# A change to a kernel

A Trainium2 kernel in Tile for eight cores. Each change is traced through the code before it is run; then its result is given, and at the end why.

## The inputs

From the reference program:

~~~python
kernel_name = 'mk_flamingo_gated_d1_seqx_r8_37eb9a'
~~~

The reference program's inputs, by name, type and shape, before any split over the cores:

~~~text
x: bfloat16 [8, 100, 128]
ctx_512: bfloat16 [8, 1444, 64]
g_xattn: bfloat16 [1]
g_ffn: bfloat16 [1]
L0_xattn_Wq: bfloat16 [128, 1024]
L0_xattn_Wk: bfloat16 [64, 1024]
L0_xattn_Wv: bfloat16 [64, 1024]
L0_xattn_Wo: bfloat16 [1024, 128]
L0_xattn_bo: bfloat16 [128]
L0_ffn_w_gate: bfloat16 [352, 128]
L0_ffn_w_up: bfloat16 [352, 128]
L0_ffn_w_down: bfloat16 [128, 352]
~~~

## The kernel

This version passes the check below.

~~~python
import math
from concourse import bass, mybir
from concourse.masks import make_identity
F32 = mybir.dt.float32
BF16 = mybir.dt.bfloat16
F16 = mybir.dt.float16
I32 = mybir.dt.int32
ALU = mybir.AluOpType
ACT = mybir.ActivationFunctionType
AX = mybir.AxisListType
ET = mybir.EngineType
NB, N, D = 8, 100, 128
M, C = 1444, 64
MT, MR = 11, 36
IF = 352
IS = IF // 8
ALL = ("core_a", "core_b", "hbm")
def input_shard_spec():
    return {
        "x": (ALL, None, None),
        "ctx_512": (ALL, None, None),
        "L0_ffn_w_gate": (ALL, None),
        "L0_ffn_w_up": (ALL, None),
    }
def b3(ap):
    return ap.rearrange("p (b k) -> p b k", k=16)
def kernel(tc, ins, outs):
    nc = tc.nc
    out = outs[0]
    x, ctx = ins["x"], ins["ctx_512"]
    V, S, G, T = nc.vector, nc.scalar, nc.gpsimd, nc.tensor
    with (
        tc.sbuf_pool(name="cst", bufs=1) as cp,
        tc.sbuf_pool(name="wrk", bufs=2) as wp,
        tc.psum_pool(name="ps", bufs=1) as pp,
        tc.manual_schedule(engines={ET.PE, ET.DVE, ET.Activation, ET.Pool, ET.SP}),
    ):
        def sb(shape, dt, name):
            return cp.tile(shape, dt, name=name)
        def ms(shape, dt, name):
            return pp.tile(shape, dt, name=name, tag="ms", bufs=2)
        x_sb = sb([N, D], BF16, "x_sb")
        ctx_c = sb([128, MT, C], BF16, "ctx_c")
        wq = sb([128, 1024], BF16, "wq")
        wk = sb([64, 1024], BF16, "wk")
        wv = sb([64, 1024], BF16, "wv")
        wo = sb([128, 8, D], BF16, "wo")
        tl = sb([128, C + 1], BF16, "tl")
        wgu = sb([2 * IS, D], BF16, "wgu")
        wd = sb([128, IF], BF16, "wd")
        gb = sb([128, 2], BF16, "gb")
        bo = sb([N, D], BF16, "bo")
        warm = sb([128, 512], BF16, "warm")
        wkTz = sb([128, 8, 2, 2, C], BF16, "wkTz")
        wv_bd = sb([128, 8, 128], BF16, "wv_bd")
        ctxT = sb([128, 7, 128], BF16, "ctxT")
        ctxa = sb([128, MT, C + 1], BF16, "ctxa")
        NAT = 6
        ats = [sb([128, 832], BF16, f"at{k}") for k in range(NAT)]
        cst = sb([128, 3], F32, "cst")
        nc.sync.dma_start(out=x_sb[:], in_=x[0])
        S.dma_start(out=wq[:, 0:256], in_=ins["L0_xattn_Wq"][:, 0:256])
        S.preload_act_table_set("natural_log_exp_and_others")
        nc.sync.dma_start(out=wk[:, 0:256], in_=ins["L0_xattn_Wk"][:, 0:256])
        nc.sync.dma_start(out=ctx_c[:], in_=ctx[0, 0 : 128 * MT, :].rearrange("(p t) c -> p t c", t=MT))
        V.memset(warm[:], 0.0)
        V.memset(wkTz[:, 0:2], 0.0)
        V.memset(tl[:], 0.0)
        V.memset(tl[0:MR, C : C + 1], 1.0)
        V.memset(tl[64 : 64 + MR, C : C + 1], 1.0)
        V.memset(cst[:, 0:1], 1e-5)
        V.memset(cst[:, 1:2], math.log(1e12))
        nc.sync.dma_start(out=tl[0:MR, 0:C], in_=ctx[0, 128 * MT : M, :])
        nc.sync.dma_start(out=tl[64 : 64 + MR, 0:C], in_=ctx[0, 128 * MT : M, :])
        nc.sync.dma_start(out=wk[:, 256:1024], in_=ins["L0_xattn_Wk"][:, 256:1024])
        nc.sync.dma_start(out=wq[:, 256:1024], in_=ins["L0_xattn_Wq"][:, 256:1024])
        ident = sb([128, 128], BF16, "ident")
        make_identity(nc, ident[:])
        ident16 = sb([128, 128], F16, "ident16")
        G.tensor_copy(out=ident16[:], in_=ident[:])
        V.memset(ctxT[64:128, 5:7, :], 0.0)
        V.memset(wkTz[:, 2:8], 0.0)
        G.memset(ctxa[:, :, C : C + 1], 1.0)
        for k in range(NAT):
            G.memset(ats[k][:, 600:832], 0.0)
        G.tensor_copy(out=ctxa[:, :, 0:C], in_=ctx_c[:])
        nc.sync.dma_start(out=wv[:], in_=ins["L0_xattn_Wv"][:, :])
        nc.sync.dma_start(out=wo[:], in_=ins["L0_xattn_Wo"].rearrange("(p d) e -> d p e", d=128))
        nc.sync.dma_start(out=wd[:], in_=ins["L0_ffn_w_down"][:, :])
        nc.sync.dma_start(out=wgu[0:IS], in_=ins["L0_ffn_w_gate"][:, :])
        nc.sync.dma_start(out=wgu[IS : 2 * IS], in_=ins["L0_ffn_w_up"][:, :])
        G.dma_start(out=gb[:, 0:1], in_=ins["g_xattn"][:].partition_broadcast(128))
        G.dma_start(out=gb[:, 1:2], in_=ins["g_ffn"][:].partition_broadcast(128))
        G.dma_start(out=bo[:], in_=ins["L0_xattn_bo"][:].partition_broadcast(N))
        G.memset(wv_bd[:], 0.0)
        wps = pp.tile([128, 512], F32, name="wps", tag="sc", bufs=2)
        for _ in range(6):
            T.matmul(wps[:], warm[:, 0:128], warm[:], start=True, stop=True)
        def ln_stats(srcs, name):
            k = len(srcs)
            sts = wp.tile([N, 6 * k], F32, name=name + "_st")
            for j, a in enumerate(srcs):
                V.bn_stats(out=sts[:, 6 * j : 6 * j + 6], in_=a)
            mv = wp.tile([N, 2], F32, name=name + "_mv")
            V.bn_aggr(out=mv[:], in_=sts[:])
            ln = wp.tile([N, 1], F32, name=name + "_ln")
            S.activation(out=ln[:], in_=mv[:, 1:2], func=ACT.Ln, bias=cst[0:N, 0:1])
            return mv, ln
        qt = sb([128, 4, 400], F16, "qt")
        xlT = sb([128, N], F16, "xlT")
        st = {}
        vcopy, scopy = V.tensor_copy, S.copy
        mv1, ln1 = ln_stats([x_sb[:]], "l1")
        rstd1 = wp.tile([N, 1], F32, name="rstd1")
        S.activation(out=rstd1[:], in_=ln1[:], func=ACT.Exp, scale=-0.5)
        def wk_tr(p0, p1):
            t = ms([128, 8, C], BF16, "wktp")
            for p in range(p0, p1):
                T.transpose(t[:, p - p0, :], wk[:, 128 * p : 128 * p + 128], ident[0:64, 0:64])
            st["wkt"] = t
        def wk_ev(p0, p1, r, cpy):
            n = p1 - p0
            sl = slice(64 * r, 64 * r + 64)
            cpy(out=wkTz[sl, p0:p1, r], in_=st["wkt"][sl, 0:n, :].unsqueeze(2).to_broadcast([64, n, 2, C]))
        wk_tr(0, 2)
        wk_ev(0, 2, 0, scopy)
        wk_ev(0, 2, 1, scopy)
        xl = sb([N, D], F16, "xl")
        V.tensor_scalar(out=xl[:], in0=x_sb[:], scalar1=mv1[:, 0:1], scalar2=rstd1[:], op0=ALU.subtract, op1=ALU.mult)
        def fill(n):
            for _ in range(n):
                T.matmul(wps[:, 0:128], warm[:, 0:128], warm[:, 0:128], start=True, stop=True)
        fill(3)
        cpp = pp.tile([128, 5, 128], BF16, name="cpp", tag="sc", bufs=2)
        def ctx_tr(g0, g1):
            for g in range(g0, g1):
                T.transpose(cpp[:, g, :], ctx_c[:, 2 * g : 2 * g + 2, :].rearrange("p t c -> p (t c)"), ident[:])
        xlT_p = pp.tile([128, N], F16, name="xlT_p", tag="pv1", bufs=1)
        T.transpose(xlT_p[:], xl[:], ident16[0:N, 0:N])
        vcopy(out=xlT[:], in_=xlT_p[:])
        ctx_tr(0, 1)
        fill(2)
        scopy(out=ctxT[:, 0:1, :], in_=cpp[:, 0:1, :])
        qT0 = sb([128, 2, N], F16, "qT0")
        q0p = [pp.tile([128, N], F32, name=f"q0p{j}", tag=f"pv{j}", bufs=1) for j in range(2)]
        for j in range(2):
            T.matmul(q0p[j][:], wq[:, 128 * j : 128 * j + 128], xlT[:], start=True, stop=True)
            (vcopy, scopy)[j](out=qT0[:, j], in_=q0p[j][:])
        ctx_tr(1, 5)
        qp0 = [ms([128, 2, N], F32, f"qp0{j}") for j in range(2)]
        for j in range(2):
            for r in range(2):
                T.matmul(
                    qp0[j][:, r, :], wkTz[:, j, r].rearrange("p two c -> p (two c)"), qT0[:, j], start=True, stop=True
                )
            (vcopy, scopy)[j](out=qt[:, 0, 200 * j : 200 * j + 200], in_=qp0[j][:].rearrange("p h n -> p (h n)"))
        def ctx_rest():
            c2 = pp.tile([128, 2, 128], BF16, name="c2", tag="pv0", bufs=1)
            T.transpose(c2[0:64, 0, :], ctx_c[:, 10, :], ident[:])
            T.transpose(c2[0:64, 1, 0:MR], tl[0:MR, 0:C], ident[0:MR, 0:MR])
            vcopy(out=ctxT[:, 1:5, :], in_=cpp[:, 1:5, :])
            vcopy(out=ctxT[0:64, 5, :], in_=c2[0:64, 0, :])
            vcopy(out=ctxT[64:128, 5, 0:MR], in_=c2[0:64, 1, 0:MR])
            vcopy(out=ctxT[64:128, 6, 64 : 64 + MR], in_=c2[0:64, 1, 0:MR])
        ctx_rest()
        fill(4)
        def q_mm(q):
            t = ms([128, 2, N], F32, "qmp")
            for j in range(2):
                T.matmul(t[:, j, :], wq[:, 256 * q + 128 * j : 256 * q + 128 * j + 128], xlT[:], start=True, stop=True)
            st["qmp"] = t
        def q_ev(q):
            qT = wp.tile([128, 2, N], F16, name="qT")
            vcopy(out=qT[:], in_=st["qmp"][:])
            st["qT"] = qT
        def qt_mm(q):
            t = ms([128, 4, N], F32, "qtp")
            for h in range(4):
                T.matmul(
                    t[:, h, :], wkTz[:, 2 * q + h // 2, h % 2].rearrange("p two c -> p (two c)"), st["qT"][:, h // 2, :],
                    start=True, stop=True,
                )
            st["qtp"] = t
        def qt_ev(q):
            vcopy(out=qt[:, q, :], in_=st["qtp"][:].rearrange("p h n -> p (h n)"))
        NG = 6
        def score(i):
            q, g = divmod(i, NG)
            sc = pp.tile([128, 1024], F32, name="sc", tag="sc", bufs=2)
            T.matmul(sc[:, 112:512], ctxT[0:64, g, :], qt[0:64, q, :], start=True, stop=True)
            if g < 5:
                w = 400
                T.matmul(sc[:, 512:912], ctxT[64:128, g, :], qt[64:128, q, :], start=True, stop=True)
            else:
                w = 200
                T.matmul(sc[:, 512:712], ctxT[64:128, 5, :], qt[64:128, q, 0:200], start=True, stop=False)
                T.matmul(sc[:, 512:712], ctxT[64:128, 6, :], qt[64:128, q, 200:400], start=False, stop=True)
            S.activation(out=ats[i % NAT][:, 0 : 400 + w], in_=sc[:, 112 : 512 + w], func=ACT.Exp, scale=0.125)
        pv = {}
        def pvmm(i):
            q, g = divmod(i, NG)
            at = ats[i % NAT]
            if g == 0:
                pv[q] = [pp.tile([128, 4, C + 1], F32, name=f"pv{r}", tag=f"pv{r}", bufs=1) for r in range(2)]
            for u in range(2):
                t = 2 * g + u
                for h in range(4):
                    for r in range(2):
                        sl = slice(64 * r, 64 * r + 64)
                        if t < MT:
                            o = u * 400 + h * N
                            rhs = ctxa[sl, t, :]
                        else:
                            if h // 2 != r:
                                continue
                            o = 400 + (h % 2) * N
                            rhs = tl[sl, :]
                        T.matmul(
                            pv[q][r][:, h, :], at[sl, o : o + 128], rhs, start=t == 0 and h == 0, stop=t >= MT - 1,
                            skip_group_check=True,
                        )
        xacc = [sb([N, D + 1], F32, f"xacc{k}") for k in range(5)]
        wvo = sb([128, 8, D + 1], F16, "wvo")
        tg = sb([128, 2], F32, "tg")
        def fin_a(q, eng=None):
            sB = wp.tile([N, 4, C + 1], F32, name="sB")
            vcopy(out=sB[:], in_=pv[q][1][0:N])
            s = wp.tile([N, 4, C + 1], F32, name="s")
            V.tensor_tensor(out=s[:], in0=pv[q][0][0:N], in1=sB[:], op=ALU.add)
            rec = wp.tile([N, 4, 1], F32, name="rec")
            V.reciprocal(out=rec[:], in_=s[:, :, C : C + 1])
            on = wp.tile([N, 4, C], F16, name="on")
            (eng or G).tensor_tensor(out=on[:], in0=s[:, :, 0:C], in1=rec[:].to_broadcast([N, 4, C]), op=ALU.mult)
            st["on"] = on
        def fin_b(q):
            otp = ms([128, 2, N], F16, "otp")
            for j in range(2):
                T.transpose(otp[:, j, :], st["on"][:, 2 * j : 2 * j + 2].rearrange("p h c -> p (h c)"), ident16[0:N, 0:N])
            st["otp"] = otp
        def fin_be(q):
            ot = wp.tile([128, 2, N], F16, name="ot")
            vcopy(out=ot[:], in_=st["otp"][:])
            st["ot"] = ot
        def fin_c(q):
            acc = ms([N, D + 1], F32, "acc")
            for j in range(2):
                T.matmul(acc[:], st["ot"][:, j, :], wvo[:, 2 * q + j, :], start=j == 0, stop=j == 1)
            st["acc"] = acc
        def fin_ce(q):
            V.scalar_tensor_tensor(
                out=xacc[q + 1][:], in0=st["acc"][:], scalar=tg[0:N, 0:1], in1=xacc[q][:], op0=ALU.mult, op1=ALU.add
            )
        def dummy(n):
            t = pp.tile([128, 512], F32, name="dum", tag="sc", bufs=2)
            for _ in range(n):
                T.matmul(t[:], warm[:, 0:128], warm[:], start=True, stop=True)
        def fin_last():
            p0, p1 = pv[3]
            sB, s_, rec, on, ot = [], [], [], [], []
            otp = ms([128, 2, N], F16, "otp")
            acc = ms([N, D + 1], F32, "acc")
            for j in range(2):
                hs = slice(2 * j, 2 * j + 2)
                sB.append(wp.tile([N, 2, C + 1], F32, name=f"lsB{j}"))
                scopy(out=sB[j][:], in_=p1[0:N, hs])
            for j in range(2):
                hs = slice(2 * j, 2 * j + 2)
                s_.append(wp.tile([N, 2, C + 1], F32, name=f"ls{j}"))
                V.tensor_tensor(out=s_[j][:], in0=p0[0:N, hs], in1=sB[j][:], op=ALU.add)
            for j in range(2):
                rec.append(wp.tile([N, 2, 1], F32, name=f"lrec{j}"))
                V.reciprocal(out=rec[j][:], in_=s_[j][:, :, C : C + 1])
            for j in range(2):
                on.append(wp.tile([N, 2, C], F16, name=f"lon{j}"))
                V.tensor_tensor(out=on[j][:], in0=s_[j][:, :, 0:C], in1=rec[j][:].to_broadcast([N, 2, C]), op=ALU.mult)
            dummy(4)
            for j in range(2):
                T.transpose(otp[:, j, :], on[j][:].rearrange("p h c -> p (h c)"), ident16[0:N, 0:N])
            for j in range(2):
                ot.append(wp.tile([128, N], F16, name=f"lot{j}"))
                (scopy, vcopy)[j](out=ot[j][:], in_=otp[:, j, :])
                T.matmul(acc[:], ot[j][:], wvo[:, 6 + j, :], start=j == 0, stop=j == 1)
            for o in (slice(0, 64), slice(64, D + 1)):
                V.scalar_tensor_tensor(
                    out=xacc[4][:, o], in0=acc[:, o], scalar=tg[0:N, 0:1], in1=xacc[3][:, o], op0=ALU.mult, op1=ALU.add
                )
        def wv_tr():
            t = ms([128, 8, C], BF16, "wvtp")
            for p in range(8):
                T.transpose(t[:, p, :], wv[:, 128 * p : 128 * p + 128], ident[0:64, 0:64])
            st["wvt"] = t
        def wv_ev(r):
            sl = slice(64 * r, 64 * r + 64)
            vcopy(out=wv_bd[sl, :, C * r : C * r + C], in_=st["wvt"][sl])
        def wvo_mm(hf):
            t = ms([128, 4, D], F32, "wvp")
            for k in range(4):
                T.matmul(t[:, k, :], wv_bd[:, 4 * hf + k, :], wo[:, 4 * hf + k, :], start=True, stop=True)
            st["wvp"] = t
        def wvo_ev(hf):
            hs = slice(4 * hf, 4 * hf + 4)
            sm = wp.tile([128, 4, 1], F32, name="sm")
            V.tensor_reduce(out=sm[:, :, 0], in_=st["wvp"][:], axis=AX.X, op=ALU.add)
            V.scalar_tensor_tensor(
                out=wvo[:, hs, 0:D], in0=sm[:].to_broadcast([128, 4, D]), scalar=-1.0 / D, in1=st["wvp"][:],
                op0=ALU.mult, op1=ALU.add,
            )
            V.tensor_scalar(out=wvo[:, hs, D : D + 1], in0=sm[:], scalar1=1.0 / D, scalar2=None, op0=ALU.mult)
        def gates():
            e2, e3, e4 = (sb([128, 2], F32, f"e{k}") for k in (2, 3, 4))
            yield S.activation(out=e2[:], in_=gb[:], func=ACT.Exp, scale=2.0)
            yield V.tensor_scalar(out=e3[:], in0=e2[:], scalar1=1.0, scalar2=None, op0=ALU.add)
            yield V.reciprocal(out=e4[:], in_=e3[:])
            yield V.tensor_scalar(out=tg[:], in0=e4[:], scalar1=-2.0, scalar2=1.0, op0=ALU.mult, op1=ALU.add)
            xb = sb([N, D], F32, "xb")
            yield V.scalar_tensor_tensor(out=xb[:], in0=bo[:], scalar=tg[0:N, 0:1], in1=x_sb[:], op0=ALU.mult, op1=ALU.add)
            sx = sb([N, 6], F32, "sx")
            yield V.bn_stats(out=sx[:], in_=xb[:])
            mx = sb([N, 2], F32, "mx")
            yield V.bn_aggr(out=mx[:], in_=sx[:])
            G.tensor_copy(out=xacc[0][:, D : D + 1], in_=mx[:, 0:1])
            yield G.tensor_scalar(out=xacc[0][:, 0:D], in0=xb[:], scalar1=mx[:, 0:1], scalar2=None, op0=ALU.subtract)
        def e2m1(ex, v):
            return V.tensor_scalar(out=ex, in0=v.bitcast(I32), scalar1=0x7F800000, scalar2=None, op0=ALU.bitwise_and)
        def magic(mg, ex):
            return V.tensor_scalar(out=mg, in0=ex.bitcast(F32), scalar1=96.0, scalar2=96.0, op0=ALU.mult, op1=ALU.max)
        def wquant(src, rows, nblk, dst, nm):
            w = nblk * 16
            am, sc, rs, rt = (sb([128, nblk], F32, nm + k) for k in ("am", "sc", "rs", "rt"))
            xn = sb([128, w], F32, nm + "xn")
            ex = sb([128, w], I32, nm + "ex")
            mg, t, qq = (sb([128, w], BF16, nm + k) for k in ("_mg", "_t", "_qq"))
            R = slice(0, rows)
            yield V.tensor_reduce(out=am[R], in_=b3(src), axis=AX.X, op=ALU.max, apply_absolute_value=True)
            yield V.tensor_scalar(out=sc[R], in0=am[R], scalar1=1.0 / 6.0, scalar2=1e-12, op0=ALU.mult, op1=ALU.max)
            yield V.reciprocal(out=rs[R], in_=sc[R])
            yield V.tensor_scalar(out=rt[R], in0=rs[R], scalar1=1.0 - 2.0**-15, scalar2=None, op0=ALU.mult)
            yield G.tensor_tensor(out=b3(xn[R]), in0=b3(src), in1=rt[R].unsqueeze(2).to_broadcast([rows, nblk, 16]), op=ALU.mult)
            yield e2m1(ex[R], xn[R])
            yield magic(mg[R], ex[R])
            yield V.tensor_tensor(out=t[R], in0=xn[R], in1=mg[R], op=ALU.add)
            yield V.tensor_tensor(out=qq[R], in0=t[R], in1=mg[R], op=ALU.subtract)
            yield G.tensor_tensor(out=b3(dst), in0=b3(qq[R]), in1=sc[R].unsqueeze(2).to_broadcast([rows, nblk, 16]), op=ALU.mult)
        wguq = sb([2 * IS, D], F16, "wguq")
        wdq = sb([128, IF], BF16, "wdq")
        wguT = sb([128, 2 * IS], F16, "wguT")
        wall = sb([128, NB, 2 * IS], F16, "wall")
        wdT = sb([128, 4, D], BF16, "wdT")
        qg = wquant(wgu[:], 2 * IS, 8, wguq[:], "wg")
        qd = wquant(wd[:], 128, 22, wdq[:], "wd")
        CH = [(0, 96), (96, 80), (176, 96), (272, 80)]
        def wgu_tr():
            t = ms([128, 2 * IS], F16, "wgtp")
            T.transpose(t[:], wguq[:], ident16[0 : 2 * IS, 0 : 2 * IS])
            st["wgt"] = t
        def wgu_ev():
            vcopy(out=wguT[:], in_=st["wgt"][:])
        def wd_tr():
            t = ms([128, 4, D], BF16, "wdtp")
            for k, (o, w) in enumerate(CH):
                T.transpose(t[0:w, k, :], wdq[:, o : o + w], ident[:])
            st["wdt"] = t
        def wd_ev():
            t = st["wdt"]
            vcopy(out=wdT[0:96, 0:4:2], in_=t[0:96, 0:4:2])
            vcopy(out=wdT[0:80, 1:4:2], in_=t[0:80, 1:4:2])
        mine = sb([N, D], BF16, "mine")
        every = sb([N, NB, D], BF16, "every")
        with tc.collective(replica_groups=[list(range(8))], shared_outs=[wall[:], every[:]], sems=2) as cc:
            s_w, s_o = cc.sems
            inc = {}
            def wsend():
                inc["w"] = cc.remote_dma_broadcast_einops(wall[:], wguT[:], remote_sem=s_w, repeat="R p f -> S p R f")
                cc.wait_inc(s_w, inc["w"], acquire=[wall[:]])
            pre, post = {}, {}
            gt = gates()
            nx = lambda *gs: [lambda g=g: next(g) for g in gs]
            def at_pre(i, *fs):
                pre.setdefault(i, []).extend(fs)
            def at_post(i, *fs):
                post.setdefault(i, []).extend(fs)
            at_post(0, lambda: wk_tr(2, 8))
            at_pre(1, lambda: wk_ev(2, 8, 0, vcopy))
            at_post(1, lambda: q_mm(1))
            at_pre(2, lambda: q_ev(1), lambda: wk_ev(2, 8, 1, vcopy))
            at_pre(3, *nx(qg, gt))
            at_post(3, lambda: qt_mm(1), lambda: q_mm(2))
            at_pre(4, lambda: qt_ev(1), lambda: q_ev(2), *nx(qg, gt))
            at_pre(5, *nx(qg, gt, qd))
            at_post(5, wv_tr)
            at_pre(6, lambda: wv_ev(0), lambda: wv_ev(1), *nx(qg, qg, gt))
            at_post(6, lambda: qt_mm(2), lambda: q_mm(3))
            at_pre(7, lambda: qt_ev(2), lambda: q_ev(3), *nx(qd))
            at_pre(8, lambda: fin_a(0), *nx(qd, gt))
            at_pre(9, *nx(qg, qd, qd, gt, qg))
            at_post(9, lambda: qt_mm(3), lambda: wvo_mm(0))
            at_pre(10, lambda: qt_ev(3), *nx(qg, gt, qg, qg, gt))
            at_pre(11, lambda: wvo_ev(0))
            at_post(11, lambda: fin_b(0), lambda: wvo_mm(1))
            at_pre(12, lambda: fin_be(0), *nx(qd, qd))
            at_pre(13, lambda: wvo_ev(1))
            at_post(13, lambda: fin_c(0), wgu_tr)
            at_pre(14, wgu_ev, wsend, lambda: fin_ce(0), lambda: fin_a(1))
            at_pre(15, *nx(qd, qd))
            at_pre(16, *nx(qd))
            at_post(17, lambda: fin_b(1), wd_tr)
            at_pre(18, lambda: fin_be(1), wd_ev)
            at_post(18, lambda: fin_c(1))
            at_pre(19, lambda: fin_ce(1))
            at_pre(20, lambda: fin_a(2, V))
            at_post(21, lambda: fin_b(2))
            at_pre(22, lambda: fin_be(2))
            at_post(22, lambda: fin_c(2))
            at_pre(23, lambda: fin_ce(2))
            pend = []
            NI = 4 * NG
            for i in range(NI):
                score(i)
                pend.append(i)
                for f in pre.get(i, []):
                    f()
                n = 0
                while pend and n < 2:
                    lag = 3 if pend[0] % NG == 0 and pend[0] else 2
                    if i < pend[0] + lag:
                        break
                    pvmm(pend.pop(0))
                    n += 1
                for f in post.get(i, []):
                    f()
            for k in pend:
                pvmm(k)
            fin_last()
            xc = xacc[4]
            H2 = [slice(0, 64), slice(64, 128)]
            sq = sb([N, D], F32, "sq")
            ss = sb([N, 1], F32, "ss")
            S.activation(out=sq[:], in_=xc[:, 0:D], func=ACT.Square, accum_out=ss[:])
            ln2, r12, rstd2 = (sb([N, 1], F32, k) for k in ("ln2", "r12", "rstd2"))
            S.activation(out=ln2[:], in_=ss[:], func=ACT.Ln, scale=1.0 / D, bias=cst[0:N, 0:1])
            S.activation(out=r12[:], in_=ln2[:], func=ACT.Exp, scale=-0.5, bias=cst[0:N, 1:2])
            S.activation(out=rstd2[:], in_=ln2[:], func=ACT.Exp, scale=-0.5)
            S.preload_act_table_set("silu_and_others")
            x1 = sb([N, D], F32, "x1")
            G.tensor_scalar(out=x1[:], in0=xc[:, 0:D], scalar1=xc[:, D : D + 1], scalar2=None, op0=ALU.add)
            class Q:
                def __init__(z, src, dst, nblk, nm):
                    w = nblk * 16
                    z.src, z.dst = src, dst
                    z.am, z.sc, z.rs, z.s2 = (sb([N, nblk], F32, nm + k) for k in ("am", "sc", "rs", "s2"))
                    z.xn = sb([N, w], F32, nm + "xn")
                    z.ex = sb([N, w], I32, nm + "ex")
                    z.mg, z.t, z.q = (sb([N, w], BF16, nm + k) for k in ("_mg", "_t", "_qq"))
                    z.bc = lambda a: a.unsqueeze(2).to_broadcast([N, nblk, 16])
                    z.dsc = z.sc
                def red(z):
                    V.tensor_reduce(out=z.am[:], in_=b3(z.src), axis=AX.X, op=ALU.max, apply_absolute_value=True)
                def scl(z, clamp):
                    V.tensor_scalar(out=z.sc[:], in0=z.am[:], scalar1=1.0 / 6.0, scalar2=clamp, op0=ALU.mult, op1=ALU.max)
                def rcp(z):
                    V.reciprocal(out=z.rs[:], in_=z.sc[:])
                def rsc(z, r):
                    V.tensor_scalar(out=z.s2[:], in0=z.sc[:], scalar1=r, scalar2=None, op0=ALU.mult)
                    z.dsc = z.s2
                def nrm(z, e=V):
                    e.tensor_tensor(out=b3(z.xn[:]), in0=b3(z.src), in1=z.bc(z.rs[:]), op=ALU.mult)
                def exp2(z):
                    e2m1(z.ex[:], z.xn[:])
                def mag(z):
                    magic(z.mg[:], z.ex[:])
                def r1(z):
                    V.tensor_tensor(out=z.t[:], in0=z.xn[:], in1=z.mg[:], op=ALU.add)
                def r2(z):
                    V.tensor_tensor(out=z.q[:], in0=z.t[:], in1=z.mg[:], op=ALU.subtract)
                def out(z):
                    V.tensor_tensor(out=b3(z.dst), in0=b3(z.q[:]), in1=z.bc(z.dsc[:]), op=ALU.mult)
            xq = sb([N, D], F16, "xq")
            xam, x6, xrs, xs2 = (sb([N, 8], F32, f"x{k}") for k in ("am", "six", "rs", "s2"))
            qs = [Q(xc[:, o], xq[:, o], 4, f"xq{k}") for k, o in enumerate(H2)]
            for k, z in enumerate(qs):
                b = slice(4 * k, 4 * k + 4)
                z.am, z.rs, z.dsc = xam[:, b], xrs[:, b], xs2[:, b]
                z.red()
            V.tensor_scalar(out=x6[:], in0=xam[:], scalar1=1.0 / 6.0, scalar2=1e-30, op0=ALU.mult, op1=ALU.max)
            V.reciprocal(out=xrs[:], in_=x6[:])
            for z in qs:
                V.scalar_tensor_tensor(
                    out=b3(z.xn[:]), in0=z.bc(z.rs[:]), scalar=r12[:], in1=b3(z.src), op0=ALU.min, op1=ALU.mult
                )
            for z in qs:
                z.exp2()
            V.tensor_scalar(out=xs2[:], in0=x6[:], scalar1=rstd2[:], scalar2=1e-12, op0=ALU.mult, op1=ALU.max)
            for step in (Q.mag, Q.r1, Q.r2, Q.out):
                for z in qs:
                    step(z)
            dummy(9)
            xqp = ms([128, N], F16, "xqp")
            T.transpose(xqp[:], xq[:], ident16[0:N, 0:N])
            xqT = sb([128, N], F16, "xqT")
            vcopy(out=xqT[:], in_=xqp[:])
            hq = sb([N, IF], BF16, "hq")
            hT = sb([128, 4, N], BF16, "hT")
            hh = sb([N, IF], F32, "hh")
            sg = sb([N, IF], F32, "sg")
            up1 = sb([N, 176], F32, "up1")
            wgv = wall[:, :, 0:IS]
            wuv = wall[:, :, IS : 2 * IS]
            def rcols(v, k):
                return v[:, 4 * k : 4 * k + 4, :]
            gpa = [pp.tile([N, 4, IS], F32, name=f"gp{k}", tag=f"pv{k}", bufs=1) for k in range(2)]
            upa = [ms([N, 4, IS], F32, f"up{k}") for k in range(2)]
            fl = lambda a: a[:].rearrange("p r j -> p (r j)")
            for k in range(2):
                T.matmul(gpa[k][:], xqT[:], rcols(wgv, k), start=True, stop=True)
            for k in range(2):
                T.matmul(upa[k][:], xqT[:], rcols(wuv, k), start=True, stop=True)
            HV = [slice(0, 176), slice(176, 352)]
            for k, o in enumerate(HV):
                S.activation(out=sg[:, o], in_=fl(gpa[k]), func=ACT.Silu)
            scopy(out=up1[:], in_=fl(upa[1]))
            G.tensor_tensor(out=hh[:, HV[1]], in0=sg[:, HV[1]], in1=up1[:], op=ALU.mult)
            V.tensor_tensor(out=hh[:, HV[0]], in0=sg[:, HV[0]], in1=fl(upa[0]), op=ALU.mult)
            a, b = [Q(hh[:, o], hq[:, o], 11, f"h{k}") for k, o in enumerate(HV)]
            a.red(); a.scl(1e-12); a.rcp(); a.nrm()
            b.red(); b.scl(1e-12); b.rcp(); b.nrm(G)
            a.exp2(); a.mag(); a.r1(); b.exp2(); a.r2(); b.mag(); a.out(); b.r1(); b.r2(); b.out()
            dummy(10)
            hp = [pp.tile([128, 2, N], BF16, name=f"hp{k}", tag=f"pv{k}", bufs=1) for k in range(2)]
            for k, (o, w) in enumerate(CH):
                T.transpose(hp[k // 2][0:w, k % 2, :], hq[:, o : o + w], ident[0:N, 0:N])
            for k in range(2):
                cpy = (scopy, vcopy)[k]
                cpy(out=hT[0:96, 2 * k], in_=hp[k][0:96, 0])
                cpy(out=hT[0:80, 2 * k + 1], in_=hp[k][0:80, 1])
            dp = ms([N, D], F32, "dp")
            for k, (o, w) in enumerate(CH):
                T.matmul(dp[:], hT[0:w, k, :], wdT[0:w, k, :], start=k == 0, stop=k == 3)
            V.scalar_tensor_tensor(out=mine[:], in0=dp[:], scalar=tg[0:N, 1:2], in1=x1[:], op0=ALU.mult, op1=ALU.add)
            inc["o"] = cc.remote_dma_broadcast_einops(every[:], mine[:], remote_sem=s_o, repeat="R p f -> S p R f")
            cc.wait_inc(s_o, inc["o"], acquire=[every[:]])
        nc.sync.dma_start(out=out.rearrange("r p f -> p r f"), in_=every[:])
~~~

## The check

Each version is built for the chip and then run in the instruction-level simulator with its race detector on. The run must end, and the outputs must be finite and agree with the reference within bounds. A version can fail by a data race, a semaphore race, a deadlock, NaN or inf, wrong values, a read of memory that it has not written, or a refusal by the build. The simulator fills memory that was never written with NaN and refuses most reads of bytes that still belong to an earlier tile. Tile gives a tile its slot at its first write; tiles of one tag take their slots in the order in which the code first writes them, while other ready work may be reordered; a deadlock over slots is found when the kernel is built.

## Change 1, to the kernel above

~~~diff
--- before.py
+++ after.py
@@ -14,6 +14,13 @@
 MT, MR = 11, 36
 IF = 352
 IS = IF // 8
+NG_W = 2 * IS + 32
+KA = 128
+KB = IF // 2 - KA
+O_LO, O_G = D + 1, 2 * D + 2
+O_A = O_G + 2 * IS
+O_B = O_A + 32
+PAY = O_B + 32
 ALL = ("core_a", "core_b", "hbm")
 def input_shard_spec():
     return {
@@ -21,6 +28,9 @@
         "ctx_512": (ALL, None, None),
         "L0_ffn_w_gate": (ALL, None),
         "L0_ffn_w_up": (ALL, None),
+        "L0_ffn_w_down": (ALL, None),
+        "L0_xattn_Wv": (None, ALL),
+        "L0_xattn_Wo": (ALL, None),
     }
 def b3(ap):
     return ap.rearrange("p (b k) -> p b k", k=16)
@@ -43,16 +53,15 @@
         ctx_c = sb([128, MT, C], BF16, "ctx_c")
         wq = sb([128, 1024], BF16, "wq")
         wk = sb([64, 1024], BF16, "wk")
-        wv = sb([64, 1024], BF16, "wv")
-        wo = sb([128, 8, D], BF16, "wo")
+        wv = sb([64, 128], BF16, "wv")
+        wo = sb([128, D], BF16, "wo")
         tl = sb([128, C + 1], BF16, "tl")
-        wgu = sb([2 * IS, D], BF16, "wgu")
-        wd = sb([128, IF], BF16, "wd")
+        wgd = sb([NG_W, IF // 2], BF16, "wgd")
         gb = sb([128, 2], BF16, "gb")
         bo = sb([N, D], BF16, "bo")
         warm = sb([128, 512], BF16, "warm")
         wkTz = sb([128, 8, 2, 2, C], BF16, "wkTz")
-        wv_bd = sb([128, 8, 128], BF16, "wv_bd")
+        wv_bd = sb([128, 128], BF16, "wv_bd")
         ctxT = sb([128, 7, 128], BF16, "ctxT")
         ctxa = sb([128, MT, C + 1], BF16, "ctxa")
         NAT = 6
@@ -66,6 +75,7 @@
         V.memset(warm[:], 0.0)
         V.memset(wkTz[:, 0:2], 0.0)
         V.memset(tl[:], 0.0)
+        V.memset(wgd[:, D:], 0.0)
         V.memset(tl[0:MR, C : C + 1], 1.0)
         V.memset(tl[64 : 64 + MR, C : C + 1], 1.0)
         V.memset(cst[:, 0:1], 1e-5)
@@ -84,11 +94,11 @@
         for k in range(NAT):
             G.memset(ats[k][:, 600:832], 0.0)
         G.tensor_copy(out=ctxa[:, :, 0:C], in_=ctx_c[:])
+        nc.sync.dma_start(out=wgd[0:IS, 0:D], in_=ins["L0_ffn_w_gate"][:, :])
+        nc.sync.dma_start(out=wgd[IS : 2 * IS, 0:D], in_=ins["L0_ffn_w_up"][:, :])
+        nc.sync.dma_start(out=wgd[2 * IS : NG_W, :], in_=ins["L0_ffn_w_down"].rearrange("r (t k) -> (r t) k", t=2))
         nc.sync.dma_start(out=wv[:], in_=ins["L0_xattn_Wv"][:, :])
-        nc.sync.dma_start(out=wo[:], in_=ins["L0_xattn_Wo"].rearrange("(p d) e -> d p e", d=128))
-        nc.sync.dma_start(out=wd[:], in_=ins["L0_ffn_w_down"][:, :])
-        nc.sync.dma_start(out=wgu[0:IS], in_=ins["L0_ffn_w_gate"][:, :])
-        nc.sync.dma_start(out=wgu[IS : 2 * IS], in_=ins["L0_ffn_w_up"][:, :])
+        nc.sync.dma_start(out=wo[:], in_=ins["L0_xattn_Wo"][:, :])
         G.dma_start(out=gb[:, 0:1], in_=ins["g_xattn"][:].partition_broadcast(128))
         G.dma_start(out=gb[:, 1:2], in_=ins["g_ffn"][:].partition_broadcast(128))
         G.dma_start(out=bo[:], in_=ins["L0_xattn_bo"][:].partition_broadcast(N))
@@ -130,7 +140,7 @@
         def fill(n):
             for _ in range(n):
                 T.matmul(wps[:, 0:128], warm[:, 0:128], warm[:, 0:128], start=True, stop=True)
-        fill(3)
+        fill(2)
         cpp = pp.tile([128, 5, 128], BF16, name="cpp", tag="sc", bufs=2)
         def ctx_tr(g0, g1):
             for g in range(g0, g1):
@@ -146,7 +156,7 @@
         for j in range(2):
             T.matmul(q0p[j][:], wq[:, 128 * j : 128 * j + 128], xlT[:], start=True, stop=True)
             (vcopy, scopy)[j](out=qT0[:, j], in_=q0p[j][:])
-        ctx_tr(1, 5)
+        ctx_tr(1, 4)
         qp0 = [ms([128, 2, N], F32, f"qp0{j}") for j in range(2)]
         for j in range(2):
             for r in range(2):
@@ -155,6 +165,7 @@
                 )
             (vcopy, scopy)[j](out=qt[:, 0, 200 * j : 200 * j + 200], in_=qp0[j][:].rearrange("p h n -> p (h n)"))
         def ctx_rest():
+            ctx_tr(4, 5)
             c2 = pp.tile([128, 2, 128], BF16, name="c2", tag="pv0", bufs=1)
             T.transpose(c2[0:64, 0, :], ctx_c[:, 10, :], ident[:])
             T.transpose(c2[0:64, 1, 0:MR], tl[0:MR, 0:C], ident[0:MR, 0:MR])
@@ -163,7 +174,7 @@
             vcopy(out=ctxT[64:128, 5, 0:MR], in_=c2[0:64, 1, 0:MR])
             vcopy(out=ctxT[64:128, 6, 64 : 64 + MR], in_=c2[0:64, 1, 0:MR])
         ctx_rest()
-        fill(4)
+        fill(2)
         def q_mm(q):
             t = ms([128, 2, N], F32, "qmp")
             for j in range(2):
@@ -219,8 +230,7 @@
                             pv[q][r][:, h, :], at[sl, o : o + 128], rhs, start=t == 0 and h == 0, stop=t >= MT - 1,
                             skip_group_check=True,
                         )
-        xacc = [sb([N, D + 1], F32, f"xacc{k}") for k in range(5)]
-        wvo = sb([128, 8, D + 1], F16, "wvo")
+        xacc = [sb([N, D + 1], F32, f"xacc{k}") for k in range(2)]
         tg = sb([128, 2], F32, "tg")
         def fin_a(q, eng=None):
             sB = wp.tile([N, 4, C + 1], F32, name="sB")
@@ -231,25 +241,27 @@
             V.reciprocal(out=rec[:], in_=s[:, :, C : C + 1])
             on = wp.tile([N, 4, C], F16, name="on")
             (eng or G).tensor_tensor(out=on[:], in0=s[:, :, 0:C], in1=rec[:].to_broadcast([N, 4, C]), op=ALU.mult)
-            st["on"] = on
+            st["on", q] = on
         def fin_b(q):
             otp = ms([128, 2, N], F16, "otp")
             for j in range(2):
-                T.transpose(otp[:, j, :], st["on"][:, 2 * j : 2 * j + 2].rearrange("p h c -> p (h c)"), ident16[0:N, 0:N])
+                T.transpose(otp[:, j, :], st["on", q][:, 2 * j : 2 * j + 2].rearrange("p h c -> p (h c)"), ident16[0:N, 0:N])
             st["otp"] = otp
         def fin_be(q):
-            ot = wp.tile([128, 2, N], F16, name="ot")
+            ot = sb([128, 2, N], F16, f"ot{q}")
             vcopy(out=ot[:], in_=st["otp"][:])
-            st["ot"] = ot
+            st["ot", q] = ot
+        def acc_mm(p, ot):
+            for k, o in enumerate((0, O_LO)):
+                T.matmul(
+                    st["acc"][:], ot, wall[:, p, o : o + D + 1], start=p == 0 and k == 0, stop=p == 7 and k == 1,
+                    skip_group_check=True,
+                )
         def fin_c(q):
-            acc = ms([N, D + 1], F32, "acc")
-            for j in range(2):
-                T.matmul(acc[:], st["ot"][:, j, :], wvo[:, 2 * q + j, :], start=j == 0, stop=j == 1)
-            st["acc"] = acc
-        def fin_ce(q):
-            V.scalar_tensor_tensor(
-                out=xacc[q + 1][:], in0=st["acc"][:], scalar=tg[0:N, 0:1], in1=xacc[q][:], op0=ALU.mult, op1=ALU.add
-            )
+            if q == 0:
+                st["acc"] = ms([N, D + 1], F32, "acc")
+            for j in range(2):
+                acc_mm(2 * q + j, st["ot", q][:, j, :])
         def dummy(n):
             t = pp.tile([128, 512], F32, name="dum", tag="sc", bufs=2)
             for _ in range(n):
@@ -257,8 +269,8 @@
         def fin_last():
             p0, p1 = pv[3]
             sB, s_, rec, on, ot = [], [], [], [], []
-            otp = ms([128, 2, N], F16, "otp")
-            acc = ms([N, D + 1], F32, "acc")
+            otp = [ms([128, N], F16, "otl"), pp.tile([128, N], F16, name="otl1", tag="sc", bufs=2)]
+            acc = st["acc"]
             for j in range(2):
                 hs = slice(2 * j, 2 * j + 2)
                 sB.append(wp.tile([N, 2, C + 1], F32, name=f"lsB{j}"))
@@ -275,37 +287,38 @@
                 V.tensor_tensor(out=on[j][:], in0=s_[j][:, :, 0:C], in1=rec[j][:].to_broadcast([N, 2, C]), op=ALU.mult)
             dummy(4)
             for j in range(2):
-                T.transpose(otp[:, j, :], on[j][:].rearrange("p h c -> p (h c)"), ident16[0:N, 0:N])
+                T.transpose(otp[j][:], on[j][:].rearrange("p h c -> p (h c)"), ident16[0:N, 0:N])
             for j in range(2):
                 ot.append(wp.tile([128, N], F16, name=f"lot{j}"))
-                (scopy, vcopy)[j](out=ot[j][:], in_=otp[:, j, :])
-                T.matmul(acc[:], ot[j][:], wvo[:, 6 + j, :], start=j == 0, stop=j == 1)
+                (scopy, vcopy)[j](out=ot[j][:], in_=otp[j][:])
+                acc_mm(6 + j, ot[j][:])
             for o in (slice(0, 64), slice(64, D + 1)):
                 V.scalar_tensor_tensor(
-                    out=xacc[4][:, o], in0=acc[:, o], scalar=tg[0:N, 0:1], in1=xacc[3][:, o], op0=ALU.mult, op1=ALU.add
+                    out=xacc[1][:, o], in0=acc[:, o], scalar=tg[0:N, 0:1], in1=xacc[0][:, o], op0=ALU.mult, op1=ALU.add
                 )
+        pay = sb([128, PAY], F16, "pay")
+        wall = sb([128, NB, PAY], F16, "wall")
+        G.memset(pay[:, O_B:PAY], 0.0)
         def wv_tr():
-            t = ms([128, 8, C], BF16, "wvtp")
-            for p in range(8):
-                T.transpose(t[:, p, :], wv[:, 128 * p : 128 * p + 128], ident[0:64, 0:64])
+            t = ms([128, C], BF16, "wvtp")
+            T.transpose(t[:], wv[:], ident[0:64, 0:64])
             st["wvt"] = t
-        def wv_ev(r):
-            sl = slice(64 * r, 64 * r + 64)
-            vcopy(out=wv_bd[sl, :, C * r : C * r + C], in_=st["wvt"][sl])
-        def wvo_mm(hf):
-            t = ms([128, 4, D], F32, "wvp")
-            for k in range(4):
-                T.matmul(t[:, k, :], wv_bd[:, 4 * hf + k, :], wo[:, 4 * hf + k, :], start=True, stop=True)
+        def wv_ev():
+            for r in range(2):
+                sl = slice(64 * r, 64 * r + 64)
+                vcopy(out=wv_bd[sl, C * r : C * r + C], in_=st["wvt"][sl])
+        def wvo_mm():
+            t = ms([128, D], F32, "wvp")
+            T.matmul(t[:], wv_bd[:], wo[:], start=True, stop=True)
             st["wvp"] = t
-        def wvo_ev(hf):
-            hs = slice(4 * hf, 4 * hf + 4)
-            sm = wp.tile([128, 4, 1], F32, name="sm")
-            V.tensor_reduce(out=sm[:, :, 0], in_=st["wvp"][:], axis=AX.X, op=ALU.add)
-            V.scalar_tensor_tensor(
-                out=wvo[:, hs, 0:D], in0=sm[:].to_broadcast([128, 4, D]), scalar=-1.0 / D, in1=st["wvp"][:],
-                op0=ALU.mult, op1=ALU.add,
-            )
-            V.tensor_scalar(out=wvo[:, hs, D : D + 1], in0=sm[:], scalar1=1.0 / D, scalar2=None, op0=ALU.mult)
+        def wvo_ev():
+            sm = sb([128, 1], F32, "sm")
+            V.tensor_reduce(out=sm[:], in_=st["wvp"][:], axis=AX.X, op=ALU.add)
+            wf = sb([128, D + 1], F32, "wf")
+            V.tensor_scalar(out=wf[:, D : D + 1], in0=sm[:], scalar1=1.0 / D, scalar2=None, op0=ALU.mult)
+            V.tensor_scalar(out=wf[:, 0:D], in0=st["wvp"][:], scalar1=wf[:, D : D + 1], scalar2=None, op0=ALU.subtract)
+            G.tensor_copy(out=pay[:, 0 : D + 1], in_=wf[:])
+            G.tensor_tensor(out=pay[:, O_LO : O_LO + D + 1], in0=wf[:], in1=pay[:, 0 : D + 1], op=ALU.subtract)
         def gates():
             e2, e3, e4 = (sb([128, 2], F32, f"e{k}") for k in (2, 3, 4))
             yield S.activation(out=e2[:], in_=gb[:], func=ACT.Exp, scale=2.0)
@@ -341,36 +354,25 @@
             yield V.tensor_tensor(out=t[R], in0=xn[R], in1=mg[R], op=ALU.add)
             yield V.tensor_tensor(out=qq[R], in0=t[R], in1=mg[R], op=ALU.subtract)
             yield G.tensor_tensor(out=b3(dst), in0=b3(qq[R]), in1=sc[R].unsqueeze(2).to_broadcast([rows, nblk, 16]), op=ALU.mult)
-        wguq = sb([2 * IS, D], F16, "wguq")
-        wdq = sb([128, IF], BF16, "wdq")
-        wguT = sb([128, 2 * IS], F16, "wguT")
-        wall = sb([128, NB, 2 * IS], F16, "wall")
-        wdT = sb([128, 4, D], BF16, "wdT")
-        qg = wquant(wgu[:], 2 * IS, 8, wguq[:], "wg")
-        qd = wquant(wd[:], 128, 22, wdq[:], "wd")
-        CH = [(0, 96), (96, 80), (176, 96), (272, 80)]
-        def wgu_tr():
-            t = ms([128, 2 * IS], F16, "wgtp")
-            T.transpose(t[:], wguq[:], ident16[0 : 2 * IS, 0 : 2 * IS])
-            st["wgt"] = t
-        def wgu_ev():
-            vcopy(out=wguT[:], in_=st["wgt"][:])
-        def wd_tr():
-            t = ms([128, 4, D], BF16, "wdtp")
-            for k, (o, w) in enumerate(CH):
-                T.transpose(t[0:w, k, :], wdq[:, o : o + w], ident[:])
-            st["wdt"] = t
-        def wd_ev():
-            t = st["wdt"]
-            vcopy(out=wdT[0:96, 0:4:2], in_=t[0:96, 0:4:2])
-            vcopy(out=wdT[0:80, 1:4:2], in_=t[0:80, 1:4:2])
+        wq4 = sb([128, IF // 2], F16, "wq4")
+        qg = wquant(wgd[:], NG_W, 11, wq4[0:NG_W], "wg")
+        CH = [(0, KA), (KA, KB), (KA + KB, KA), (2 * KA + KB, KB)]
+        def wgd_tr():
+            t = ms([128, NG_W], F16, "wgta")
+            T.transpose(t[:], wq4[0:NG_W, 0:KA], ident16[0:NG_W, 0:NG_W])
+            t2 = ms([KB, NG_W], F16, "wgtb")
+            T.transpose(t2[:], wq4[0:NG_W, KA : KA + KB], ident16[0:NG_W, 0:NG_W])
+            st["wgt"] = t, t2
+        def wgd_ev():
+            vcopy(out=pay[:, O_G : O_G + NG_W], in_=st["wgt"][0][:])
+            vcopy(out=pay[0:KB, O_B : O_B + 32], in_=st["wgt"][1][:, 2 * IS : NG_W])
         mine = sb([N, D], BF16, "mine")
         every = sb([N, NB, D], BF16, "every")
         with tc.collective(replica_groups=[list(range(8))], shared_outs=[wall[:], every[:]], sems=2) as cc:
             s_w, s_o = cc.sems
             inc = {}
             def wsend():
-                inc["w"] = cc.remote_dma_broadcast_einops(wall[:], wguT[:], remote_sem=s_w, repeat="R p f -> S p R f")
+                inc["w"] = cc.remote_dma_broadcast_einops(wall[:], pay[:], remote_sem=s_w, repeat="R p f -> S p R f")
                 cc.wait_inc(s_w, inc["w"], acquire=[wall[:]])
             pre, post = {}, {}
             gt = gates()
@@ -386,32 +388,28 @@
             at_pre(3, *nx(qg, gt))
             at_post(3, lambda: qt_mm(1), lambda: q_mm(2))
             at_pre(4, lambda: qt_ev(1), lambda: q_ev(2), *nx(qg, gt))
-            at_pre(5, *nx(qg, gt, qd))
+            at_pre(5, *nx(qg, gt))
             at_post(5, wv_tr)
-            at_pre(6, lambda: wv_ev(0), lambda: wv_ev(1), *nx(qg, qg, gt))
+            at_pre(6, wv_ev, *nx(qg, qg, gt))
             at_post(6, lambda: qt_mm(2), lambda: q_mm(3))
-            at_pre(7, lambda: qt_ev(2), lambda: q_ev(3), *nx(qd))
-            at_pre(8, lambda: fin_a(0), *nx(qd, gt))
-            at_pre(9, *nx(qg, qd, qd, gt, qg))
-            at_post(9, lambda: qt_mm(3), lambda: wvo_mm(0))
-            at_pre(10, lambda: qt_ev(3), *nx(qg, gt, qg, qg, gt))
-            at_pre(11, lambda: wvo_ev(0))
-            at_post(11, lambda: fin_b(0), lambda: wvo_mm(1))
-            at_pre(12, lambda: fin_be(0), *nx(qd, qd))
-            at_pre(13, lambda: wvo_ev(1))
-            at_post(13, lambda: fin_c(0), wgu_tr)
-            at_pre(14, wgu_ev, wsend, lambda: fin_ce(0), lambda: fin_a(1))
-            at_pre(15, *nx(qd, qd))
-            at_pre(16, *nx(qd))
-            at_post(17, lambda: fin_b(1), wd_tr)
-            at_pre(18, lambda: fin_be(1), wd_ev)
-            at_post(18, lambda: fin_c(1))
-            at_pre(19, lambda: fin_ce(1))
+            at_pre(7, lambda: qt_ev(2), lambda: q_ev(3), *nx(gt))
+            at_pre(8, lambda: fin_a(0), *nx(qg, gt))
+            at_pre(9, *nx(qg, gt, qg))
+            at_post(9, lambda: qt_mm(3), wvo_mm)
+            at_pre(10, lambda: qt_ev(3), *nx(qg, gt, qg))
+            at_pre(11, wvo_ev)
+            at_post(11, lambda: fin_b(0))
+            at_pre(12, lambda: fin_be(0))
+            at_post(13, wgd_tr)
+            at_pre(14, wgd_ev, wsend, lambda: fin_a(1))
+            at_post(17, lambda: fin_b(1))
+            at_pre(18, lambda: fin_be(1))
+            at_post(19, lambda: fin_c(0))
             at_pre(20, lambda: fin_a(2, V))
+            at_post(20, lambda: fin_c(1))
             at_post(21, lambda: fin_b(2))
             at_pre(22, lambda: fin_be(2))
             at_post(22, lambda: fin_c(2))
-            at_pre(23, lambda: fin_ce(2))
             pend = []
             NI = 4 * NG
             for i in range(NI):
@@ -431,7 +429,7 @@
             for k in pend:
                 pvmm(k)
             fin_last()
-            xc = xacc[4]
+            xc = xacc[1]
             H2 = [slice(0, 64), slice(64, 128)]
             sq = sb([N, D], F32, "sq")
             ss = sb([N, 1], F32, "ss")
@@ -503,8 +501,8 @@
             hh = sb([N, IF], F32, "hh")
             sg = sb([N, IF], F32, "sg")
             up1 = sb([N, 176], F32, "up1")
-            wgv = wall[:, :, 0:IS]
-            wuv = wall[:, :, IS : 2 * IS]
+            wgv = wall[:, :, O_G : O_G + IS]
+            wuv = wall[:, :, O_G + IS : O_A]
             def rcols(v, k):
                 return v[:, 4 * k : 4 * k + 4, :]
             gpa = [pp.tile([N, 4, IS], F32, name=f"gp{k}", tag=f"pv{k}", bufs=1) for k in range(2)]
@@ -530,12 +528,14 @@
                 T.transpose(hp[k // 2][0:w, k % 2, :], hq[:, o : o + w], ident[0:N, 0:N])
             for k in range(2):
                 cpy = (scopy, vcopy)[k]
-                cpy(out=hT[0:96, 2 * k], in_=hp[k][0:96, 0])
-                cpy(out=hT[0:80, 2 * k + 1], in_=hp[k][0:80, 1])
-            dp = ms([N, D], F32, "dp")
+                cpy(out=hT[0:KA, 2 * k], in_=hp[k][0:KA, 0])
+                cpy(out=hT[0:KB, 2 * k + 1], in_=hp[k][0:KB, 1])
+            dp = ms([N, NB, 16], F32, "dp")
             for k, (o, w) in enumerate(CH):
-                T.matmul(dp[:], hT[0:w, k, :], wdT[0:w, k, :], start=k == 0, stop=k == 3)
-            V.scalar_tensor_tensor(out=mine[:], in0=dp[:], scalar=tg[0:N, 1:2], in1=x1[:], op0=ALU.mult, op1=ALU.add)
+                ob = (O_A, O_B)[k % 2]
+                wdv = wall[0:w, :, ob : ob + 32].rearrange("p r (d t) -> p r d t", t=2)[:, :, :, k // 2]
+                T.matmul(dp[:], hT[0:w, k, :], wdv, start=k == 0, stop=k == 3)
+            V.scalar_tensor_tensor(out=mine[:], in0=dp[:].rearrange("p r d -> p (r d)"), scalar=tg[0:N, 1:2], in1=x1[:], op0=ALU.mult, op1=ALU.add)
             inc["o"] = cc.remote_dma_broadcast_einops(every[:], mine[:], remote_sem=s_o, repeat="R p f -> S p R f")
             cc.wait_inc(s_o, inc["o"], acquire=[every[:]])
         nc.sync.dma_start(out=out.rearrange("r p f -> p r f"), in_=every[:])
~~~

### Trace

**Step 1, the hunks.**
- Constants: NG_W=120, KA=128, KB=48, O_LO=129, O_G=258, O_A=346, O_B=378, PAY=410.
- Shard spec: w_down rows, Wv columns and Wo rows are now split over eight cores.
- Tiles: `wv` [64,128], `wo` [128,128], `wgd` [120,176] replacing `wgu` and `wd`, `wv_bd` [128,128]; a memset of `wgd[:, D:]`.
- DMAs: reordered, with w_down entering rows 88:120 of `wgd`.
- `fill` counts change, and `ctx_tr(4,5)` moves into `ctx_rest`.
- `xacc` shrinks to 2 and `wvo` goes; `on` is keyed by q, and `ot0..2` are separate tiles.
- `acc` becomes one `ms` tile across all four q; `fin_last` puts one transpose in `ms` and one in `sc`.
- `pay` and a larger `wall` carry Wvo high and low parts, gate, up and down.
- One `wquant` generator; `wgd_tr` and `wgd_ev`; a new pre/post schedule.
- Tail: new `CH`, `wall` columns, and `wdv` read straight from `wall`.

**Step 2, `wgd` coverage.** Is every byte written before `wquant` reads 120x176? Gate fills rows 0:44 and up rows 44:88, columns 0:128. The memset fills columns 128:176 on all 120 rows. The down DMA then overwrites rows 88:120 in full; its source [16,352] viewed as "(r t) k" is [32,176]. The overlapping memset and DMA touch one tile, so Tile orders them. The zero blocks give am=0, sc=1e-12, rs=1e12, xn=0, magic 96, and 96-96=0. No NaN arises. A 352-column down row has 22 blocks of 16, and each half holds 11 whole ones, so the scale grouping is unchanged.

**Step 3, generator counts.** `wquant` yields 10 times. The `qg` calls are pre 3, 4, 5 (3), 6 (2), 8 (1), 9 (2), 10 (2), which total 10. `gates` yields 8 times, with `gt` once in each of pre 3 to 10, which is 8. Does anything read a result early? `wgd_tr` is at post 13, after pre 10. `xacc[0]` is complete at pre 10 and read only in `fin_last`. No StopIteration occurs.

**Step 4, `pay` coverage.** `wvo_ev` writes 0:129 and 129:258. `wgd_ev` writes 258:378 on 128 partitions, and 378:410 on partitions 0:48. `G.memset(pay[:, O_B:PAY], 0.0)` covers the other 80 partitions of the last columns. All 410 columns are therefore written before `wsend` at pre 14. In `wgd_ev`, `t2[:, 88:120]` is 32 columns on 48 partitions, matching `pay[0:KB, 378:410]`. The transposes write F16 from F16 into contiguous even widths of 120, so pairs of slots stay aligned.

**Step 5, operands of `wvo_ev`.** VectorE reads one PSUM tensor per instruction, with `wf[:, D:D+1]` as a pointer scalar. Pool reads only `wf` and `pay`, both in SBUF, so the Trainium skill's PSUM page, which bars GpSimd from PSUM, is respected. The subtraction mixes F32 and F16, and its output 129:258 is disjoint from its input 0:129. The reduction lands in F32. The value is wvp minus the row mean, with mean in column D: the same function as the removed code, now split into high and low parts.

**Step 6, which head is in which slot?** Core r holds Wv columns 128r to 128r+127 and Wo rows 128r to 128r+127. Its transpose gives two heads at partitions 0:64 and 64:128, and `wv_ev` puts them in diagonal blocks. So `wall[:, r]` equals the former `wvo[:, r]`. The slot order is the one the gate shards used, against w_down columns in plain order.

**Step 7, the shared accumulator.** Calls run p=0,1 (post 19), 2,3 (post 20), 4,5 (post 22), 6,7 (`fin_last`). Each p adds high and low. Only p=0, k=0 has start, and only p=7, k=1 has stop. Could another start clear the bits? The Trainium skill's PSUM page limits the clear to the output's bank and quadrants, and no other live tile shares this bank. Columns 0:129 are all written by the first matmul, so later ones add. `xacc[1]` = tg*acc + `xacc[0]` equals the old four-step chain.

**Step 8, can `ms` lock up with `acc` holding a slot?** The tag has two slots. otp(1) is written at post 17 and evacuated at pre 18. `acc` is first written at post 19. otp(2) takes the other slot at post 21 and is released after pre 22. `otl` then needs one slot, with `acc` still live. Slots come from a free pool, so otp(2)'s slot serves; strict rotation would hand `otl` the slot of `acc` and lock, but a free pool does not rotate. The second transpose goes to `sc`, after `dum`, when scores 22 and 23 are consumed by their activations. Earlier, `wgta` and `wgtb` occupy both slots at post 13: `wvp` was read at pre 11 and otp(0) at pre 12. Both are evacuated at pre 14. After `acc` come `xqp`, two `upa` tiles and `dp`, each with its predecessors read. Banks: 4 for `sc`, 2 for `pv`, 2 for `ms`, making 8.

**Step 9, waiting for `wall` in the loop.** PE first reads `wall` at post 19. `wsend` and `cc.wait_inc(s_w, ..., acquire=[wall[:]])` come at pre 14 in program order. Does the send depend on anything PE does after post 19? It needs `pay`, hence `wvo_mm` at post 9 and `wgd_tr` at post 13. No cycle across cores appears, because each core sends before it needs others' data. The engine that carries the wait is not shown, but work before pre 14 never waits on it. `wall` is written once, so no peer can overwrite a region being read.

**Step 10, lifetimes of `on` and `ot`.** `on` is written at pre 8, 14, 20 and read at post 11, 17, 21. `ot0` and `ot1` wait until post 19 and 20, but have separate names in the one-buffer pool, so nothing reuses them.

**Step 11, the down projection.** `CH` is (0,128), (128,48), (176,128), (304,48), summing to 352. The transposes go to `hp[k//2][0:w, k%2]`, and copies to hT slots 0 to 3 with 128, 48, 128, 48 partitions. For k=2, `wdv` is O_A with t=1: partition f is down row r*16+d, column 176+f. For k=3, O_B with t=1 gives column 304+f. Output index r*16+d is the feature order `x1` has. Stepping two elements stays within a partition. BF16 by F16 is a mix: `wq` BF16 against `xlT` F16 is already run by the version that passes, with the operand roles alike. Down weights are now F16 rather than BF16, which is finer.

**Step 12, smaller hunks.** `ctx_tr(4,5)` still precedes `vcopy(out=ctxT[:, 1:5, :], ...)`. `wps` and `cpp` still share the two `sc` slots, both dead before the scores need them. `wall` grows by about 5 KiB per partition, against removed `wo`, `wvo`, `wd` and their scratch.

**Step 13, weighing.** Indices, coverage and yields agree. The riskiest new access is the long-lived `acc` in a two-slot tag while `fin_last` allocates `otl`; the evacuation `vcopy(out=ot[:], in_=st["otp"][:])` at pre 22 returns the other slot. The remaining doubt is the builder's slot policy and the early acquire of `wall`. The forecast is a pass, with a deadlock over slots as the likeliest alternative.

Verdict before the run: it passes the check (chance of passing: 82 in 100).

### Result

The version passed the check.

## Why change 1 passed

A near version read memory that it had not written, or went out of bounds:

~~~text
concourse.bass_interp.WorkerFailure: Worker process crashed during simulation: 1 (exit code 1), 3 (exit code 1), 5 (exit code 1), 8 (exit code 1)
Worker 1 raised RuntimeError: Attempt to read data for sbuf tensor pay_235 (id: 41) accessed memory that's partially uninitialized
(The other workers' errors are in this exception's `raised`, and on stderr.)
~~~

From that version to this one:

~~~diff
--- before.py
+++ after.py
@@ -299,4 +299,5 @@
         pay = sb([128, PAY], F16, "pay")
         wall = sb([128, NB, PAY], F16, "wall")
+        G.memset(pay[:, O_B:PAY], 0.0)
         def wv_tr():
             t = ms([128, C], BF16, "wvtp")
~~~

The send `cc.remote_dma_broadcast_einops(wall[:], pay[:], ...)` reads all of `pay`, 128 partitions by 410 columns, so every byte must have been written. `wvo_ev` writes columns 0:258 and `wgd_ev` writes 258:378, both on all 128 partitions. The last 32 columns, 378:410, receive transposed data only through `pay[0:KB, O_B : O_B + 32]`, which is 48 partitions. `G.memset(pay[:, O_B:PAY], 0.0)` supplies the other 80 partitions: 80 x 32 F16 values, 5120 bytes. It stands before `wgd_ev` in the code, so the later copy overwrites rows 0:48 with the weights.

The near version differs by that line alone. Its message says a read of `pay_235` "accessed memory that's partially uninitialized". The message names the tensor but not the reading instruction; by the code, the broadcast is the only instruction that reads columns 378:410 of `pay`. The deciding rule, that a `repeat=` broadcast such as this one may not read bytes never written, comes from the check as stated and from the message.

The later readers use `wall[0:w, :, ob : ob + 32]` with w = 48 for `O_B`, so the padding rows never enter a matmul. By the code, the missing memset would therefore send unused garbage on a chip without altering the output (not run).

The other main risk, `acc` held from post 19 in the two-slot `ms` tag, stays clear because `vcopy(out=ot[:], in_=st["otp"][:])` frees the other slot for `otl`.

The trace in hindsight. The forecast was right. Step 4 decided it: it counted 48 of 128 partitions in columns 378:410 and closed the rest with the memset, which the near version's run confirms. Step 13 nevertheless ranked `acc` as the riskiest access.

Step 12 is false in "removed `wo`": `wo` remains, shrunk from [128, 8, 128] to [128, 128], 2048 to 256 bytes per partition.

Step 8 rested on the slot policy, "a free pool does not rotate"; the build's acceptance settles that this order does not lock here. Step 9 left open which engine carries the wait. The settled fact is that `cc.wait_inc` by default executes nothing and holds no engine; later accesses to `wall` wait. Step 6 rested on an unseen shard order, which the agreeing values support.

To carry over. When several results are packed into one broadcast tile, check that the writes cover the tile's whole partition-by-column rectangle, including padding rows that no receiver uses.
